# A change to a kernel

A Trainium2 kernel in Tile for eight cores. Each change is traced through the code before it is run; then its result is given, and at the end why.

## The inputs

From the reference program:

~~~python
kernel_name = 'mk_seq_preln_d1_jaxref_r4_edf942'
_drawn_inputs = setup_float32
def setup_float32(seed: int=0):
    np.random.seed(seed)
    _w = jnp.asarray
    def _L0_attn_setup():
        import jax, jax.numpy as jnp
        import numpy as np
        import math
        B, S, D = (8, 512, 256)
        def _trunc_normal(key, shape, fan_in, fan_out):
            std = math.sqrt(2.0 / (fan_in + fan_out))
            return jax.random.truncated_normal(key, -3.0, 3.0, shape, jnp.float32) * std
        key = jax.random.key(0)
        kx, kq, kk, kv, ko = jax.random.split(key, 5)
        return {'in_features': jax.random.normal(kx, (B, S, D), jnp.float32), 'Wq': _trunc_normal(kq, (D, D), D, D), 'Wk': _trunc_normal(kk, (D, D), D, D), 'Wv': _trunc_normal(kv, (D, D), D, D), 'Wo': _trunc_normal(ko, (D, D), D, D)}
    _L0_attn_in = _L0_attn_setup()
    def _L0_ffn_setup():
        import jax, jax.numpy as jnp
        import numpy as np
        E = 8
        D = 256
        H = 512
        TOP_K = 2
        key = jax.random.key(0)
        k_x, k_g, k_w1, k_w2 = jax.random.split(key, 4)
        B, S = (4, 512)
        inp = {'input': jax.random.normal(k_x, (B, S, D), dtype=jnp.float32), 'Wg': jax.random.normal(k_g, (D, E), dtype=jnp.float32) * 0.02, 'W1': jax.random.normal(k_w1, (E, D, H), dtype=jnp.float32) * 0.02, 'b1': jnp.zeros((E, H), dtype=jnp.float32), 'W2': jax.random.normal(k_w2, (E, H, D), dtype=jnp.float32) * 0.02, 'b2': jnp.zeros((E, D), dtype=jnp.float32)}
        return inp
    _L0_ffn_in = _L0_ffn_setup()
    _d = {'L0_attn_in_features': _L0_attn_in['in_features'], 'L0_attn_Wq': _L0_attn_in['Wq'], 'L0_attn_Wk': _L0_attn_in['Wk'], 'L0_attn_Wv': _L0_attn_in['Wv'], 'L0_attn_Wo': _L0_attn_in['Wo'], 'L0_ffn_Wg': _L0_ffn_in['Wg'], 'L0_ffn_W1': _L0_ffn_in['W1'], 'L0_ffn_b1': _L0_ffn_in['b1'], 'L0_ffn_W2': _L0_ffn_in['W2'], 'L0_ffn_b2': _L0_ffn_in['b2']}
    _x0 = _d['L0_attn_in_features']
    _d['L0_attn_in_features'] = jax.random.normal(jax.random.fold_in(jax.random.key(0), 1), (1, 4096, 256), dtype=_x0.dtype)
    del _x0
    return _d
def setup_float32(seed=0):
    import zlib
    import numpy as np
    out = dict(_drawn_inputs(seed))
    spreads = {'L0_ffn_b1': (0.0, 0.365), 'L0_ffn_b2': (0.0, 0.1)}
    factors = {}
    for name, (base, spread) in spreads.items():
        noise = np.random.default_rng([zlib.crc32(name.encode()), seed]).standard_normal(out[name].shape)
        drawn = base * np.exp(spread * noise) if base else spread * noise
        out[name] = jnp.asarray(drawn.astype(out[name].dtype))
    for name, factor in factors.items():
        out[name] = (out[name] * factor).astype(out[name].dtype)
    return out
def setup_inputs():
    return {k: jnp.asarray(v).astype(jnp.bfloat16) for k, v in setup_float32(0).items()}
~~~

## The kernel

This version passes the check below.

~~~python
import contextlib
import ml_dtypes
import numpy as np
import concourse.bass as bass
import concourse.tile as tile
from concourse import bass_isa, mybir
BF = mybir.dt.bfloat16
F32 = mybir.dt.float32
I32 = mybir.dt.int32
U32 = mybir.dt.uint32
ACT = mybir.ActivationFunctionType
ALU = mybir.AluOpType
AX = mybir.AxisListType
EPS = 1e-5
SCALE = 1.0 / 16.0
CAP = 56
BOUND = 70.0
def input_shard_spec():
    return {}
def kernel(tc, ins, outs):
    nc = tc.nc
    x = ins["L0_attn_in_features"][0]
    out = outs[0][0]
    pid = nc.sync.partition_id()
    p = np.arange(128)[:, None]
    mask_np = np.stack([(8 * (p % 16) + p // 16 <= 8 * np.arange(16)[None, :] + c) for c in range(8)])
    mask_tab = nc.inline_tensor(mask_np.astype(ml_dtypes.bfloat16), name="mask_tab")
    cb_np = np.concatenate(
        [
            np.eye(128),
            (p < np.arange(128)[None, :]).astype(np.float64),
            np.broadcast_to(np.arange(1, CAP + 1)[None, :], (128, CAP)),
            np.broadcast_to(np.arange(8)[None, :], (128, 8)),
        ],
        axis=1,
    )
    cb_tab = nc.inline_tensor(cb_np.astype(ml_dtypes.bfloat16), name="cb_tab")
    st = contextlib.ExitStack()
    with st:
        const = st.enter_context(tc.sbuf_pool(name="const", bufs=1))
        work = st.enter_context(tc.sbuf_pool(name="work", bufs=3))
        ptp = st.enter_context(tc.sbuf_pool(name="ptp", bufs=4))
        ps_s = st.enter_context(tc.psum_pool(name="ps_s", bufs=3))
        ps_o = st.enter_context(tc.psum_pool(name="ps_o", bufs=1))
        ps_t = st.enter_context(tc.psum_pool(name="ps_t", bufs=3))
        xq = const.tile([128, 4, 256], BF, name="xq")
        xqv = x.rearrange("(j p c) d -> p j c d", p=128, c=8)
        for js in (slice(0, 1), slice(1, 4)):
            nc.sync.dma_start(out=xq[:, js].unsqueeze(2), in_=xqv[:, js, bass.ds(pid, 1), :])
        EN = mybir.EngineType
        order = tc.manual_schedule(engines={EN.PE, EN.Pool})
        order.__enter__()
        start = tc.manual_schedule(engines={EN.PE, EN.Pool, EN.DVE, EN.Activation})
        start.__enter__()
        epst = const.tile([128, 1], F32, name="epst")
        nc.vector.memset(epst[:], EPS)
        nc.scalar.preload_act_table_set("natural_log_exp_and_others")
        cb = const.tile([128, 128 + 128 + CAP + 8], BF, name="cb")
        nc.scalar.dma_start(out=cb[:], in_=cb_tab[:, :])
        wts = {n: const.tile([128, 2, 256], BF, name=n) for n in ("Wq", "Wk", "Wv", "Wo")}
        def load_w(eng, n):
            eng.dma_start(out=wts[n][:], in_=ins["L0_attn_" + n].rearrange("(t p) d -> p t d", p=128))
        load_w(nc.scalar, "Wq")
        load_w(nc.scalar, "Wk")
        mask = const.tile([128, 16], BF, name="mask")
        nc.sync.dma_start(out=mask[:], in_=mask_tab[bass.ds(pid, 1), :, :].rearrange("o p i -> (o p) i"))
        ident = cb[:, 0:128]
        upper = cb[:, 128:256]
        iota_c = cb[:, 256:256 + CAP]
        iota8 = cb[:, 256 + CAP:264 + CAP]
        wg = const.tile([128, 2, 8], BF, name="wg")
        nc.sync.dma_start(out=wg[:], in_=ins["L0_ffn_Wg"].rearrange("(t p) e -> p t e", p=128))
        b1r = const.tile([32, 128], BF, name="b1r")
        nc.sync.dma_start(out=b1r[:], in_=ins["L0_ffn_b1"].rearrange("e (t p) -> (e t) p", p=128))
        load_w(nc.sync, "Wv")
        load_w(nc.sync, "Wo")
        w1 = const.tile([128, 8, 2, 512], BF, name="w1")
        w2 = const.tile([128, 8, 4, 256], BF, name="w2")
        w1v = ins["L0_ffn_W1"].rearrange("e (t p) h -> p e t h", p=128)
        w2v = ins["L0_ffn_W2"].rearrange("e (t p) d -> p e t d", p=128)
        xnq = [const.tile([128, 256], BF, name="xnq%d" % j) for j in range(4)]
        xnqT = [const.tile([128, 16, 2, 8], BF, name="xnqT%d" % j) for j in range(4)]
        vn = [const.tile([128, 8, 256], BF, name="vn%d" % j) for j in range(4)]
        xnT = [const.tile([128, 8, 256], BF, name="xnT%d" % j) for j in range(4)]
        qT = [const.tile([128, 2, 256], BF, name="qT%d" % h) for h in range(2)]
        res = [const.tile([128, 256], BF, name="res%d" % j) for j in range(4)]
        late = [const.tile([128, 8, 256], BF, name="late%d" % j) for j in range(4)]
        flags = const.tile([1, 8, 8], F32, name="flags")
        every = [const.tile([128, 8, 256], BF, name="every%d" % j) for j in range(4)]
        cc = st.enter_context(tc.collective(replica_groups=[list(range(8))], shared_outs=[v[:] for v in vn + xnT + every + late + [flags]], sems=17))
        def rsqrt(y, v, n):
            ve = work.tile([128, n], F32, name="nv%d" % n)
            nc.scalar.activation(ve[:], v, ACT.Ln, bias=epst[:])
            nc.scalar.activation(y, ve[:], ACT.Exp, scale=-0.5)
        def ln(dst, src, js):
            n = len(js)
            stats = work.tile([128, n, 6], F32, name="stats%d" % n)
            mv = work.tile([128, n, 2], F32, name="mv%d" % n)
            rstd = work.tile([128, n], F32, name="rstd%d" % n)
            for i, j in enumerate(js):
                nc.vector.bn_stats(out=stats[:, i, :], in_=src(j))
                nc.vector.bn_aggr(out=mv[:, i, :], in_=stats[:, i, :])
            rsqrt(rstd[:], mv[:, :, 1], n)
            for i, j in enumerate(js):
                nc.vector.tensor_scalar(out=dst(j), in0=src(j), scalar1=mv[:, i, 0:1], scalar2=rstd[:, i:i + 1], op0=ALU.subtract, op1=ALU.mult)
        warm = const.tile([128, 512], BF, name="warm")
        nc.vector.memset(warm[:], 0.0)
        pw = ps_s.tile([128, 512], F32, name="pw", tag="s")
        def warm_up(n):
            for _ in range(n):
                nc.tensor.matmul(pw[:], lhsT=warm[:, 0:128], rhs=warm[:], start=True, stop=True)
        warm_up(6)
        stats = const.tile([128, 4, 6], F32, name="statsq")
        mv = const.tile([128, 4, 2], F32, name="mvq")
        std = const.tile([128, 4], F32, name="stdq")
        rstd = const.tile([128, 4], F32, name="rstdq")
        M = const.tile([128, 2, 256], BF, name="M")
        def stat(j):
            nc.vector.bn_stats(out=stats[:, j, :], in_=xq[:, j, :])
        def aggr(j):
            nc.vector.bn_aggr(out=mv[:, j, :], in_=stats[:, j, :])
        def root(js):
            nc.scalar.activation(std[:, js], mv[:, js, 1], ACT.Ln, bias=epst[:])
            nc.scalar.activation(rstd[:, js], std[:, js], ACT.Exp, scale=-0.5)
        def norm(j):
            nc.vector.tensor_scalar(out=xnq[j][:], in0=xq[:, j, :], scalar1=mv[:, j, 0:1], scalar2=rstd[:, j:j + 1], op0=ALU.subtract, op1=ALU.mult)
        def turn(j):
            pt = ps_t.tile([128, 2, 128], BF, name="ptq", tag="t")
            for a in range(2):
                nc.tensor.transpose(pt[:, a, :], xnq[j][:, 128 * a:128 * a + 128], ident)
            nc.vector.tensor_copy(xnqT[j][:].rearrange("p b k a -> p k a b"), pt[:].rearrange("p k (a b) -> p k a b", b=16))
            nc.vector.memset(xnq[j][:, 255:256], 1.0)
        def send_keys(j):
            inc = cc.remote_dma_broadcast_einops(xnT[j][:], xnqT[j][:].rearrange("p b k a -> p (b k a)"), remote_sem=cc.sems[j], repeat="R p f -> S p R f")
            cc.wait_inc(cc.sems[j], inc, acquire=[xnT[j][:]])
            inc = cc.remote_dma_broadcast_einops(
                vn[j][:], xnq[j][:], remote_sem=cc.sems[4 + j], repeat="R (a b) d -> S (R b) a d", sizes=dict(a=8, b=16)
            )
            cc.wait_inc(cc.sems[4 + j], inc, acquire=[vn[j][:]])
        def query(j):
            pt = ps_t.tile([128, 2, 128], F32, name="ptq2", tag="t")
            for a in range(2):
                for k in range(2):
                    nc.tensor.matmul(pt[:, a, :], lhsT=M[:, k, 128 * a:128 * a + 128], rhs=xnqT[j][:, :, k, :].rearrange("p b a -> p a b"), start=(k == 0), stop=(k == 1))
            nc.scalar.copy(qT[j // 2][:, :, 128 * (j % 2):128 * (j % 2) + 128], pt[:])
        pm_ = ps_t.tile([128, 2, 256], F32, name="pm_", tag="t")
        for a in range(2):
            for k in range(2):
                nc.tensor.matmul(pm_[:, a, :], lhsT=wts["Wq"][:, k, 128 * a:128 * a + 128], rhs=wts["Wk"][:, k, :], start=(k == 0), stop=(k == 1))
        warm_up(3)
        stat(0)
        aggr(0)
        root(slice(0, 1))
        stat(1)
        aggr(1)
        root(slice(1, 2))
        nc.scalar.copy(M[:], pm_[:])
        for j in (0, 1):
            norm(j)
        for j in (0, 1):
            turn(j)
            send_keys(j)
        query(0)
        query(1)
        stat(2)
        stat(3)
        aggr(2)
        aggr(3)
        root(slice(2, 4))
        warm_up(5)
        norm(2)
        norm(3)
        wvl = const.tile([128, 2, 1], F32, name="wvl")
        wvd = const.tile([128, 2, 256], BF, name="wvd")
        Wov = const.tile([128, 2, 257], BF, name="Wov")
        WoT = const.tile([128, 2, 256], BF, name="WoT")
        b1t = const.tile([128, 32], F32, name="b1t")
        nb1 = const.tile([128, 32], F32, name="nb1")
        def make_wov0():
            ptw = ps_t.tile([128, 2, 256], BF, name="ptw", tag="t")
            for a in range(2):
                for b in range(2):
                    nc.tensor.transpose(ptw[:, a, 128 * b:128 * b + 128], wts["Wo"][:, b, 128 * a:128 * a + 128], ident)
            nc.vector.tensor_copy(WoT[:], ptw[:])
        def make_wov1():
            pt = ps_t.tile([128, 2, 256], F32, name="ptv", tag="t")
            for a in range(2):
                for k in range(2):
                    nc.tensor.matmul(pt[:, a, :], lhsT=wvd[:, k, 128 * a:128 * a + 128], rhs=WoT[:, k, :], start=(k == 0), stop=(k == 1))
            nc.vector.tensor_copy(Wov[:, :, 0:256], pt[:])
            nc.gpsimd.memset(Wov[:, 0, 256:257], 0.0)
            nc.gpsimd.tensor_copy(Wov[:, 1, 256:257], ident[:, 127:128])
            ptb = ps_t.tile([128, 32], BF, name="ptb", tag="t")
            nc.tensor.transpose(ptb[:], b1r[:], ident[:32, :32])
            nc.vector.tensor_copy(b1t[:], ptb[:])
            nc.gpsimd.tensor_scalar(out=nb1[:], in0=b1t[:], scalar1=-1.0, scalar2=None, op0=ALU.mult)
        ones = const.tile([128, 128], BF, name="ones")
        nc.gpsimd.memset(ones[:], 1.0)
        over = const.tile([128, 36], BF, name="over")
        flag = const.tile([1, 8], F32, name="flag")
        flagf = const.tile([1, 8], F32, name="flagf")
        flagi = const.tile([1, 1], I32, name="flagi")
        def check_queries(h):
            qsq = work.tile([128, 2, 256], BF, name="qsq")
            nc.gpsimd.tensor_tensor(out=qsq[:], in0=qT[h][:], in1=qT[h][:], op=ALU.mult)
            yield
            pn = ps_t.tile([128, 2], F32, name="pn", tag="t")
            for t in range(2):
                for k in range(2):
                    nc.tensor.matmul(pn[:, t:t + 1], lhsT=qsq[:, k, 128 * t:128 * t + 128], rhs=ones[:, 0:1], start=(k == 0), stop=(k == 1))
            nc.vector.tensor_scalar(out=over[:, 2 * h:2 * h + 2], in0=pn[:], scalar1=BOUND * BOUND, scalar2=None, op0=ALU.is_gt)
            yield
        def send_flags():
            pf = ps_t.tile([128, 36], F32, name="pf", tag="t")
            nc.tensor.matmul(pf[:], lhsT=ones[:], rhs=over[:], start=True, stop=True)
            nc.vector.reduce_max(flag[:, 0:1], pf[0:1, :], axis=AX.X)
            nc.gpsimd.tensor_copy(flag[:, 1:8], flag[:, 0:1].to_broadcast([1, 7]))
            inc = cc.remote_dma_broadcast_einops(flags[:], flag[:], remote_sem=cc.sems[12], repeat="R p f -> S p R f")
            cc.wait_inc(cc.sems[12], inc, acquire=[flags[:]])
        def read_flags():
            nc.gpsimd.tensor_tensor(out=flagf[:, 0:4], in0=flags[:, 0:4, 0], in1=flags[:, 4:8, 0], op=ALU.add)
            nc.gpsimd.tensor_tensor(out=flagf[:, 4:6], in0=flagf[:, 0:2], in1=flagf[:, 2:4], op=ALU.add)
            nc.gpsimd.tensor_tensor(out=flagf[:, 6:7], in0=flagf[:, 4:5], in1=flagf[:, 5:6], op=ALU.add)
            nc.gpsimd.tensor_scalar(out=flagi[:], in0=flagf[:, 6:7], scalar1=0.0, scalar2=None, op0=ALU.is_gt)
        OT = [const.tile([128, 2, 256], BF, name="OT%d" % h) for h in range(2)]
        o = {}
        marks = {}
        def qk(h, g):
            c0 = max(0, 16 * (g - 16 * h))
            diag = g >= 16 * h
            if g == 0:
                o[h] = [ps_o.tile([128, 256], F32, name="oacc%d" % d, tag="o%d" % d) for d in range(2)]
            s = ps_s.tile([128, 2, 256], F32, name="s")
            for gi in range(2):
                a, b = divmod(g + gi, 8)
                for k in range(2):
                    mm = nc.tensor.matmul(s[:, gi, c0:], lhsT=xnT[a][:].rearrange("p r (b f) -> p (r b) f", f=16)[:, :, 8 * k + b], rhs=qT[h][:, k, c0:], start=(k == 0), stop=(k == 1))
                    marks.setdefault((h, g), mm)
            pT = ptp.tile([128, 2, 256], BF, name="pT")
            nc.scalar.activation(pT[:, :, c0:], s[:, :, c0:], ACT.Exp, scale=SCALE)
            if diag:
                for gi in range(2):
                    cs = c0 + 16 * gi
                    with tc.high_priority() if h == 1 else contextlib.nullcontext():
                        nc.vector.tensor_mul(pT[:, gi, cs:cs + 16], pT[:, gi, cs:cs + 16], mask[:])
            return pT
        def pv(h, g, pT):
            c0 = max(0, 16 * (g - 16 * h))
            diag = g >= 16 * h
            last = 14
            for gi in range(2):
                cs = c0 + (16 * gi if diag else 0)
                for d in range(2):
                    nc.tensor.matmul(o[h][d][:, cs:], lhsT=vn[(g + gi) // 8][:, (g + gi) % 8, 128 * d:128 * d + 128], rhs=pT[:, gi, cs:], start=(g + gi == 0), stop=(g == last and gi == 1))
            if g == last and h == 0:
                finish(0)
        def finish(h):
            nc.vector.tensor_copy(OT[h][:, 0, :], o[h][0][:])
            nc.scalar.copy(OT[h][:, 1, :], o[h][1][:])
        x2 = [const.tile([128, 2, 256], F32, name="x2_%d" % h) for h in range(2)]
        xn2 = [const.tile([128, 2, 256], BF, name="xn2_%d" % h) for h in range(2)]
        G = [const.tile([128, 2, 8, CAP], BF, name="G%d" % h) for h in range(2)]
        ST = [const.tile([128, 2, 4, 128], BF, name="ST%d" % h) for h in range(2)]
        Y = const.tile([128, 4, 2, 256], BF, name="Y")
        htb = [const.tile([128, 4, 2, 64], BF, name="ht%d" % i) for i in range(8)]
        Gsb = [const.tile([128, 4, 2, 64], BF, name="Gs%d" % i) for i in range(4)]
        xg = [const.tile([128, 2, 4, 4, CAP], BF, name="xg%d" % h) for h in range(2)]
        def route_stages(h):
            v = {}
            def project(t):
                v["pj", t] = pt = ps_t.tile([128, 257], F32, name="pj", tag="t")
                for k in range(2):
                    nc.tensor.matmul(pt[:], lhsT=OT[h][:, k, 128 * t:128 * t + 128], rhs=Wov[:, k, :], start=(k == 0), stop=(k == 1))
            def residual():
                rs = work.tile([128, 2], F32, name="rs")
                for t in range(2):
                    nc.vector.reciprocal(rs[:, t:t + 1], v["pj", t][:, 256:257])
                for t in range(2):
                    nc.vector.scalar_tensor_tensor(out=x2[h][:, t, :], in0=v["pj", t][:, 0:256], scalar=rs[:, t:t + 1], in1=xq[:, 2 * h + t, :], op0=ALU.mult, op1=ALU.add)
            def stats2():
                v["stats"] = work.tile([128, 2, 6], F32, name="stats2")
                v["mv"] = work.tile([128, 2, 2], F32, name="mv2")
                for t in range(2):
                    nc.vector.bn_stats(out=v["stats"][:, t, :], in_=x2[h][:, t, :])
                for t in range(2):
                    nc.vector.bn_aggr(out=v["mv"][:, t, :], in_=v["stats"][:, t, :])
                v["rstd"] = work.tile([128, 2], F32, name="rstd2")
                rsqrt(v["rstd"][:], v["mv"][:, :, 1], 2)
            def norm2():
                for t in range(2):
                    nc.vector.tensor_scalar(out=xn2[h][:, t, :], in0=x2[h][:, t, :], scalar1=v["mv"][:, t, 0:1], scalar2=v["rstd"][:, t:t + 1], op0=ALU.subtract, op1=ALU.mult)
            def transposes():
                pt = ps_t.tile([128, 2, 2, 128], BF, name="ptx", tag="t")
                for t in range(2):
                    for k in range(2):
                        nc.tensor.transpose(pt[:, k, t, :], xn2[h][:, t, 128 * k:128 * k + 128], ident)
                v["xT"] = work.tile([128, 2, 2, 128], BF, name="xT")
                (nc.scalar.copy if h else nc.vector.tensor_copy)(v["xT"][:], pt[:])
            def logits():
                pl = ps_t.tile([128, 2, 8], F32, name="pl", tag="t")
                for t in range(2):
                    for k in range(2):
                        nc.tensor.matmul(pl[:, t, :], lhsT=v["xT"][:, k, t, :], rhs=wg[:, k, :], start=(k == 0), stop=(k == 1))
                lg = pl
                v["lg"] = lg
            def choose():
                lg = v["lg"]
                m8 = work.tile([128, 2, 8], F32, name="m8")
                i8 = work.tile([128, 2, 8], U32, name="i8")
                for t in range(2):
                    nc.vector.max(out=m8[:, t, :], in_=lg[:, t, :])
                for t in range(2):
                    nc.vector.max_index(out=i8[:, t, :], in_max=m8[:, t, :], in_values=lg[:, t, :])
                oh = work.tile([128, 2, 2, 8], F32, name="oh")
                nc.vector.tensor_tensor(
                    out=oh[:], in0=iota8.unsqueeze(1).unsqueeze(1).to_broadcast([128, 2, 2, 8]), in1=i8[:, :, 0:2].unsqueeze(3).to_broadcast([128, 2, 2, 8]), op=ALU.is_equal
                )
                mk = work.tile([128, 2, 8], BF, name="mk")
                nc.vector.tensor_add(mk[:], oh[:, :, 0, :], oh[:, :, 1, :])
                v.update(m8=m8, oh=oh, mk=mk)
            def slots():
                v["pp"] = ps_t.tile([128, 2, 8], F32, name="pp", tag="t")
                nc.tensor.matmul(v["pp"][:], lhsT=upper, rhs=v["mk"][:], start=True, stop=True)
            def place():
                pp = v["pp"]
                pm = work.tile([128, 2, 8], BF, name="pm")
                nc.vector.scalar_tensor_tensor(out=pm[:], in0=pp[:], scalar=1.0, in1=v["mk"][:], op0=ALU.add, op1=ALU.mult)
                nc.gpsimd.tensor_scalar(out=over[:, 4 + 16 * h:20 + 16 * h], in0=pm[:].rearrange("p t e -> p (t e)"), scalar1=float(CAP), scalar2=None, op0=ALU.is_gt)
                for t in range(2):
                    nc.vector.tensor_tensor(out=G[h][:, t], in0=iota_c.unsqueeze(1).to_broadcast([128, 8, CAP]), in1=pm[:, t].unsqueeze(2).to_broadcast([128, 8, CAP]), op=ALU.is_equal)
            def soft():
                m8, oh = v["m8"], v["oh"]
                dl = work.tile([128, 2], F32, name="dl")
                nc.vector.tensor_sub(dl[:], m8[:, :, 1], m8[:, :, 0])
                z = work.tile([128, 2], F32, name="z")
                nc.scalar.activation(z[:], dl[:], ACT.Exp)
                s1 = work.tile([128, 2], F32, name="s1")
                s2 = work.tile([128, 2], F32, name="s2")
                nc.vector.tensor_scalar(out=s1[:], in0=z[:], scalar1=1.0, scalar2=None, op0=ALU.add)
                nc.vector.reciprocal(s1[:], s1[:])
                nc.vector.tensor_mul(s2[:], s1[:], z[:])
                v.update(s1=s1, s2=s2)
            def scores():
                oh = v["oh"]
                scb = work.tile([128, 2, 8], BF, name="scb")
                sa = work.tile([128, 2, 8], F32, name="sa")
                sb = work.tile([128, 2, 8], F32, name="sb")
                nc.gpsimd.tensor_tensor(out=sa[:], in0=oh[:, :, 0, :], in1=v["s1"][:].unsqueeze(2).to_broadcast([128, 2, 8]), op=ALU.mult)
                nc.gpsimd.tensor_tensor(out=sb[:], in0=oh[:, :, 1, :], in1=v["s2"][:].unsqueeze(2).to_broadcast([128, 2, 8]), op=ALU.mult)
                nc.gpsimd.tensor_tensor(out=scb[:], in0=sa[:], in1=sb[:], op=ALU.add)
                v["scb"] = scb
                v["Gs"] = []
                for t in range(2):
                    Gs = Gsb[2 * h + t]
                    Gv = G[h][:, t].rearrange("p (k u) c -> p k u c", u=2)
                    sv = scb[:, t].rearrange("p (k u) -> p k u", u=2)
                    for u in range(2):
                        nc.gpsimd.tensor_tensor(out=Gs[:, :, u ^ t, 0:CAP], in0=Gv[:, :, u, :], in1=sv[:, :, u:u + 1].to_broadcast([128, 4, CAP]), op=ALU.mult)
                        nc.gpsimd.tensor_copy(Gs[:, :, u ^ t, CAP:CAP + 2], sv[:, :, u:u + 1].to_broadcast([128, 4, 2]))
                    v["Gs"].append(Gs)
            def gather(t):
                for k in range(2):
                    v["pg", t, k] = pg = ps_s.tile([128, 4, 2, CAP], F32, name="pg", tag="s")
                    nc.tensor.matmul(pg[:], lhsT=xn2[h][:, t, 128 * k:128 * k + 128], rhs=G[h][:, t], start=True, stop=True)
            def take(t):
                for k in range(2):
                    dst = xg[h][:, k, :, 0:4:3, :] if t == 0 else xg[h][:, k, :, 1:3, :]
                    (nc.vector.tensor_copy if k == 0 and (t or not h) else nc.scalar.copy)(dst, v["pg", t, k][:])
            def scatter(t):
                ptS = ps_t.tile([128, 4, 128], BF, name="ptS", tag="t")
                for k in range(4):
                    nc.tensor.transpose(ptS[:, k, :], v["Gs"][t][:, k].rearrange("p u c -> p (u c)"), ident)
                v["ptS", t] = ptS
            def store(t):
                nc.scalar.copy(ST[h][:, t], v["ptS", t][:])
            return v, dict(
                project=project, residual=residual, stats=stats2, norm=norm2, transposes=transposes, logits=logits, choose=choose,
                slots=slots, place=place, soft=soft, scores=scores, gather=gather, take=take, scatter=scatter, store=store,
            )
        po, hts, pys = {}, {}, {}
        for z in htb + Gsb:
            nc.gpsimd.memset(z[:], 0.0)
        nc.gpsimd.memset(Y[:], 0.0)
        b2v = ins["L0_ffn_b2"].rearrange("(o k t) d -> o k t d", o=1, t=2)
        for t in range(2):
            nc.sync.dma_start(out=Y[64 * t + CAP + 1:64 * t + CAP + 2, :, 0, :], in_=b2v[:, :, t, :])
            nc.sync.dma_start(out=Y[64 * t + CAP + 1:64 * t + CAP + 2, :, 1, :], in_=b2v[:, :, 1 - t, :])
        def up(i):
            h, e = divmod(i, 8)
            k, u = divmod(e, 2)
            ht = htb[e]
            ph = ps_s.tile([128, 4, 2, CAP], F32, name="ph", tag="s")
            for m in range(4):
                for d in range(2):
                    nc.tensor.matmul(ph[:, m], lhsT=w1[:, e, d, 128 * m:128 * m + 128], rhs=xg[h][:, d, k, 2 * u:2 * u + 2, :], start=(d == 0), stop=(d == 1))
            hts[i] = ht, ph
        def relu(i):
            e = i % 8
            ht, ph = hts[i]
            nc.vector.tensor_tensor(out=ht[:, :, :, 0:CAP], in0=ph[:], in1=nb1[:, 4 * e:4 * e + 4].unsqueeze(2).unsqueeze(3).to_broadcast([128, 4, 2, CAP]), op=ALU.max)
        def b1_slots():
            for e in range(8):
                nc.gpsimd.tensor_copy(htb[e][:, :, :, CAP:CAP + 1], b1t[:, 4 * e:4 * e + 4].unsqueeze(2).unsqueeze(3).to_broadcast([128, 4, 2, 1]))
        def down(i):
            h, e = divmod(i, 8)
            k, u = divmod(e, 2)
            py = ps_t.tile([128, 256], F32, name="py", tag="t")
            for m in range(4):
                nc.tensor.matmul(py[:], lhsT=hts[i][0][:, m].rearrange("p t c -> p (t c)"), rhs=w2[:, e, m, :], start=(m == 0), stop=(m == 3))
            pys[i] = py
        def evict(i):
            k, u = divmod(i % 8, 2)
            py = pys[i]
            nc.scalar.copy(Y[0:CAP + 1, k, u, :], py[0:CAP + 1, :])
            nc.scalar.copy(Y[64:65 + CAP, k, 1 - u, :], py[64:65 + CAP, :])
        def combine(h, k):
            if k == 0:
                po[h] = [ps_o.tile([128, 256], F32, name="po%d" % t, tag="o%d" % t) for t in range(2)]
            for t in range(2):
                nc.tensor.matmul(po[h][t][:], lhsT=ST[h][:, t, k, :], rhs=Y[:, k, t, :], start=(k == 0), stop=(k == 3))
            if k == 3:
                for t in range(2):
                    j = 2 * h + t
                    nc.vector.tensor_add(res[j][:], po[h][t][:], x2[h][:, t, :])
                    inc = cc.remote_dma_broadcast_einops(every[j][:], res[j][:], remote_sem=cc.sems[8 + j], repeat="R p d -> S p R d")
                    cc.wait_inc(cc.sems[8 + j], inc, acquire=[every[j][:]])
                    nc.sync.dma_start(out=ov[j], in_=every[j][:])
        ov = out.rearrange("(j p c) d -> j p c d", p=128, c=8)
        pairs = [(0, g) for g in range(0, 16, 2)] + [(1, g) for g in (0, 2, 4, 16, 6, 18, 8, 20, 10, 22, 24, 12, 26, 28, 30, 14)]
        rA = route_stages(0)[1]
        rB = route_stages(1)[1]
        ops = dict(finish=finish, up=up, relu=relu, down=down, evict=evict, combine=combine, send_flags=send_flags, read_flags=read_flags)
        ops.update(("A" + n, f) for n, f in rA.items())
        ops.update(("B" + n, f) for n, f in rB.items())
        def steps_of(text):
            for one in text.replace("\n", ",").split(","):
                if one.strip():
                    n, *a = one.split()
                    yield n, *map(int, a)
        def run(text):
            for n, *a in steps_of(text):
                ops[n](*a)
        def load_experts():
            for e in range(8):
                for dd in (nc.sync.dma_start(out=w1[:, e], in_=w1v[:, e]), nc.sync.dma_start(out=w2[:, e], in_=w2v[:, e])):
                    tc.add_manual_dep(dd.ins, marks[(1, 6)].ins.name, mybir.DependencyInfo(mybir.DependencyClass.Sync, mybir.DependencyReason.DATA), reason="weights after the exchange")
        chk = [check_queries(h) for h in range(2)]
        hooks = {
            1: [lambda: query(2), lambda: query(3)], 3: [make_wov0], 5: [make_wov1], 6: [lambda: next(chk[0])], 7: [lambda: next(chk[1]), b1_slots], 11: [lambda: next(chk[0]), lambda: next(chk[1])],
            8: [lambda: run("Aproject 0, Aproject 1, Aresidual, Astats, Anorm")],
            12: [lambda: run("Atransposes")], 13: [lambda: run("Alogits, Achoose")],
            15: [lambda: run("Aslots, Aplace, Asoft, Ascores")], 16: [load_experts],
            17: [lambda: run("Agather 0, Atake 0")], 18: [lambda: run("Agather 1, Atake 1")],
        }
        LOOK = 3
        pts = {i: qk(*pairs[i]) for i in range(LOOK)}
        for j in (2, 3):
            turn(j)
            send_keys(j)
        nc.vector.tensor_copy(wvl[:], wts["Wv"][:, :, 255:256])
        for k in range(2):
            nc.vector.tensor_scalar(out=wvd[:, k, :], in0=wts["Wv"][:, k, :], scalar1=wvl[:, k, :], scalar2=None, op0=ALU.subtract)
        for i in range(len(pairs)):
            if i + LOOK < len(pairs):
                pts[i + LOOK] = qk(*pairs[i + LOOK])
            pv(*pairs[i], pts.pop(i))
            for f in hooks.get(i, []):
                f()
            if i == 1:
                start.__exit__(None, None, None)
        tail = tc.manual_schedule(engines={EN.PE, EN.Pool, EN.DVE, EN.Activation})
        tail.__enter__()
        run("""
            finish 1
            up 0, relu 0, Bproject 0, Bproject 1, Bresidual
            up 1, Ascatter 0, Astore 0, relu 1, down 0, evict 0, Ascatter 1, Bstats, Astore 1
            up 2, relu 2, Bnorm, down 1, evict 1
            up 3, relu 3, down 2, evict 2, combine 0 0, Btransposes
            up 4, relu 4, down 3, evict 3, Blogits, Bchoose
            up 5, relu 5, down 4, evict 4, combine 0 1, Bslots, Bplace
            up 6, relu 6, down 5, evict 5, Bsoft, Bscores, Bgather 0, Btake 0
            up 7, relu 7, Bgather 1, Btake 1, down 6, evict 6, combine 0 2, down 7, evict 7
            up 8, relu 8, combine 0 3, up 9, relu 9, Bscatter 0, Bstore 0, down 8, evict 8, Bscatter 1, Bstore 1
            up 10, relu 10, down 9, evict 9, send_flags
            up 11, relu 11, down 10, evict 10, combine 1 0
            up 12, relu 12, down 11, evict 11
            up 13, relu 13, down 12, evict 12, combine 1 1, read_flags
            up 14, relu 14, down 13, evict 13
            up 15, relu 15, down 14, evict 14, combine 1 2, down 15, evict 15, combine 1 3
        """)
        tail.__exit__(None, None, None)
        order.__exit__(None, None, None)
        def safe_half(h, sl, sl1):
            mneg = sl1.tile([128, 16], F32, name="mneg")
            nc.vector.tensor_scalar(out=mneg[:], in0=mask[:], scalar1=1.0, scalar2=1e30, op0=ALU.subtract, op1=ALU.mult)
            mx = sl1.tile([128, 256], F32, name="mx")
            mall = sl1.tile([128, 256], F32, name="mall")
            oo = [ps_o.tile([128, 256], F32, name="so%d" % d, tag="o%d" % d) for d in range(2)]
            def masked(g):
                c0 = max(0, 16 * (g - 16 * h))
                a, b = divmod(g, 8)
                s = ps_s.tile([128, 256], F32, name="sx", tag="s")
                for k in range(2):
                    nc.tensor.matmul(s[:, c0:], lhsT=xnT[a][:].rearrange("p r (b f) -> p (r b) f", f=16)[:, :, 8 * k + b], rhs=qT[h][:, k, c0:], start=(k == 0), stop=(k == 1))
                sd = sl.tile([128, 256], F32, name="sd")
                nc.vector.tensor_copy(sd[:, c0:], s[:, c0:])
                if g >= 16 * h:
                    nc.vector.tensor_add(sd[:, c0:c0 + 16], sd[:, c0:c0 + 16], mneg[:])
                return c0, sd
            last = 16 * h + 15
            for g in range(last + 1):
                c0, sd = masked(g)
                if g == 0:
                    nc.vector.tensor_copy(mx[:], sd[:])
                else:
                    nc.vector.tensor_max(mx[:, c0:], mx[:, c0:], sd[:, c0:])
            nc.gpsimd.partition_all_reduce(mall[:], mx[:], 128, bass_isa.ReduceOp.max)
            for g in range(last + 1):
                c0, sd = masked(g)
                nc.vector.tensor_sub(sd[:, c0:], sd[:, c0:], mall[:, c0:])
                pT = sl.tile([128, 256], BF, name="pTx")
                nc.scalar.activation(pT[:, c0:], sd[:, c0:], ACT.Exp, scale=SCALE)
                for d in range(2):
                    nc.tensor.matmul(oo[d][:, c0:], lhsT=vn[g // 8][:, g % 8, 128 * d:128 * d + 128], rhs=pT[:, c0:], start=(g == 0), stop=(g == last))
            for d in range(2):
                nc.vector.tensor_copy(OT[h][:, d, :], oo[d][:])
            v, r = route_stages(h)
            for n, *a in steps_of("project 0,project 1,residual,stats,norm,transposes,logits,choose,slots,place,soft,scores"):
                r[n](*a)
            pts = ps_t.tile([8, 2, 128], BF, name="ptsx", tag="t")
            for t in range(2):
                nc.tensor.transpose(pts[:, t, :], v["scb"][:, t, :], ident)
            b2 = sl1.tile([8, 256], BF, name="b2")
            nc.sync.dma_start(out=b2[:], in_=ins["L0_ffn_b2"][:, :])
            scT = sl1.tile([8, 2, 128], BF, name="scT")
            nc.vector.tensor_copy(scT[:], pts[:])
            scf = sl1.tile([128, 2, 8], F32, name="scf")
            nc.vector.tensor_copy(scf[:], v["scb"][:])
            for t in range(2):
                pb = ps_t.tile([128, 256], F32, name="pb", tag="t")
                nc.tensor.matmul(pb[:], lhsT=scT[:, t, :], rhs=b2[:], start=True, stop=True)
                nc.vector.tensor_add(x2[h][:, t, :], x2[h][:, t, :], pb[:])
            for e in range(8):
                ht = sl.tile([128, 4, 256], BF, name="htx")
                for m in range(4):
                    ph = ps_s.tile([128, 256], F32, name="phx", tag="s")
                    for d in range(2):
                        nc.tensor.matmul(ph[:], lhsT=w1[:, e, d, 128 * m:128 * m + 128], rhs=v["xT"][:, d].rearrange("p t q -> p (t q)"), start=(d == 0), stop=(d == 1))
                    nc.scalar.activation(ht[:, m, :], ph[:], ACT.Relu, bias=b1t[:, 4 * e + m:4 * e + m + 1])
                for t in range(2):
                    py = ps_t.tile([128, 256], F32, name="pyx", tag="t")
                    for m in range(4):
                        nc.tensor.matmul(py[:], lhsT=ht[:, m, 128 * t:128 * t + 128], rhs=w2[:, e, m, :], start=(m == 0), stop=(m == 3))
                    nc.vector.scalar_tensor_tensor(out=x2[h][:, t, :], in0=py[:], scalar=scf[:, t, e:e + 1], in1=x2[h][:, t, :], op0=ALU.mult, op1=ALU.add)
            for t in range(2):
                j = 2 * h + t
                rx = sl1.tile([128, 256], BF, name="rx%d" % t)
                nc.vector.tensor_copy(rx[:], x2[h][:, t, :])
                inc = cc.remote_dma_broadcast_einops(late[j][:], rx[:], remote_sem=cc.sems[13 + j], repeat="R p d -> S p R d")
                cc.wait_inc(cc.sems[13 + j], inc, acquire=[late[j][:]])
                nc.sync.dma_start(out=ov[j], in_=late[j][:])
        unsafe = nc.values_load(flagi[:], min_val=0, max_val=1)
        with tc.If(unsafe == 1):
            with tc.sbuf_pool(name="sl", bufs=3) as sl, tc.sbuf_pool(name="sl1", bufs=1) as sl1:
                for h in range(2):
                    safe_half(h, sl, sl1)
~~~

## The check

Each version is built for the chip and then run in the instruction-level simulator with its race detector on. The run must end, and the outputs must be finite and agree with the reference within bounds. A version can fail by a data race, a semaphore race, a deadlock, NaN or inf, wrong values, a read of memory that it has not written, or a refusal by the build. The simulator fills memory that was never written with NaN and refuses most reads of bytes that still belong to an earlier tile. Tile gives a tile its slot at its first write; tiles of one tag take their slots in the order in which the code first writes them, while other ready work may be reordered; a deadlock over slots is found when the kernel is built. The race detector takes semaphore waits and drains, with what follows from them, as order. Queue order serves between TensorE's matmuls and transposes, except in the row-tile case below; on another engine it does not order a compute instruction's write after an earlier compute instruction's read, whatever the distance. It also counts as data races, when nothing orders them, two engines on one PSUM bank and 32-partition quadrant, reads included; two matmuls from different row tiles of one tiling mode into one bank and quadrant; and two Pool instructions in which different Q7 cores both read or both write the same 16 partitions, the cores being counted from each operand's start partition. A wait on an engine's compute instruction covers its earlier compute instructions. Most reads of SBUF or PSUM bytes last written under another tensor's name are refused, padding included.

## Change 1, to the kernel above

~~~diff
--- before.py
+++ after.py
@@ -295,7 +295,7 @@
                     for k in range(2):
                         nc.tensor.transpose(pt[:, k, t, :], xn2[h][:, t, 128 * k:128 * k + 128], ident)
                 v["xT"] = work.tile([128, 2, 2, 128], BF, name="xT")
-                (nc.scalar.copy if h else nc.vector.tensor_copy)(v["xT"][:], pt[:])
+                nc.vector.tensor_copy(v["xT"][:], pt[:])
             def logits():
                 pl = ps_t.tile([128, 2, 8], F32, name="pl", tag="t")
                 for t in range(2):
@@ -329,11 +329,14 @@
                 for t in range(2):
                     nc.vector.tensor_tensor(out=G[h][:, t], in0=iota_c.unsqueeze(1).to_broadcast([128, 8, CAP]), in1=pm[:, t].unsqueeze(2).to_broadcast([128, 8, CAP]), op=ALU.is_equal)
             def soft():
-                m8, oh = v["m8"], v["oh"]
+                m8 = v["m8"]
                 dl = work.tile([128, 2], F32, name="dl")
                 nc.vector.tensor_sub(dl[:], m8[:, :, 1], m8[:, :, 0])
                 z = work.tile([128, 2], F32, name="z")
                 nc.scalar.activation(z[:], dl[:], ACT.Exp)
+                v["z"] = z
+            def norm_soft():
+                z = v["z"]
                 s1 = work.tile([128, 2], F32, name="s1")
                 s2 = work.tile([128, 2], F32, name="s2")
                 nc.vector.tensor_scalar(out=s1[:], in0=z[:], scalar1=1.0, scalar2=None, op0=ALU.add)
@@ -360,7 +363,8 @@
                     v["Gs"].append(Gs)
             def gather(t):
                 for k in range(2):
-                    v["pg", t, k] = pg = ps_s.tile([128, 4, 2, CAP], F32, name="pg", tag="s")
+                    early = h and not t
+                    v["pg", t, k] = pg = (ps_t if early else ps_s).tile([128, 4, 2, CAP], F32, name="pgt" if early else "pg", tag="t" if early else "s")
                     nc.tensor.matmul(pg[:], lhsT=xn2[h][:, t, 128 * k:128 * k + 128], rhs=G[h][:, t], start=True, stop=True)
             def take(t):
                 for k in range(2):
@@ -375,7 +379,7 @@
                 nc.scalar.copy(ST[h][:, t], v["ptS", t][:])
             return v, dict(
                 project=project, residual=residual, stats=stats2, norm=norm2, transposes=transposes, logits=logits, choose=choose,
-                slots=slots, place=place, soft=soft, scores=scores, gather=gather, take=take, scatter=scatter, store=store,
+                slots=slots, place=place, soft=soft, norm_soft=norm_soft, scores=scores, gather=gather, take=take, scatter=scatter, store=store,
             )
         po, hts, pys = {}, {}, {}
         for z in htb + Gsb:
@@ -449,8 +453,8 @@
             1: [lambda: query(2), lambda: query(3)], 3: [make_wov0], 5: [make_wov1], 6: [lambda: next(chk[0])], 7: [lambda: next(chk[1]), b1_slots], 11: [lambda: next(chk[0]), lambda: next(chk[1])],
             8: [lambda: run("Aproject 0, Aproject 1, Aresidual, Astats, Anorm")],
             12: [lambda: run("Atransposes")], 13: [lambda: run("Alogits, Achoose")],
-            15: [lambda: run("Aslots, Aplace, Asoft, Ascores")], 16: [load_experts],
-            17: [lambda: run("Agather 0, Atake 0")], 18: [lambda: run("Agather 1, Atake 1")],
+            15: [lambda: run("Asoft, Aslots, Anorm_soft, Ascores, Aplace")], 16: [load_experts],
+            17: [lambda: run("Agather 0, Atake 0")], 18: [lambda: run("Agather 1, Atake 1")], 22: [lambda: up(0)],
         }
         LOOK = 3
         pts = {i: qk(*pairs[i]) for i in range(LOOK)}
@@ -471,17 +475,16 @@
         tail = tc.manual_schedule(engines={EN.PE, EN.Pool, EN.DVE, EN.Activation})
         tail.__enter__()
         run("""
-            finish 1
-            up 0, relu 0, Bproject 0, Bproject 1, Bresidual
-            up 1, Ascatter 0, Astore 0, relu 1, down 0, evict 0, Ascatter 1, Bstats, Astore 1
-            up 2, relu 2, Bnorm, down 1, evict 1
-            up 3, relu 3, down 2, evict 2, combine 0 0, Btransposes
-            up 4, relu 4, down 3, evict 3, Blogits, Bchoose
-            up 5, relu 5, down 4, evict 4, combine 0 1, Bslots, Bplace
-            up 6, relu 6, down 5, evict 5, Bsoft, Bscores, Bgather 0, Btake 0
-            up 7, relu 7, Bgather 1, Btake 1, down 6, evict 6, combine 0 2, down 7, evict 7
-            up 8, relu 8, combine 0 3, up 9, relu 9, Bscatter 0, Bstore 0, down 8, evict 8, Bscatter 1, Bstore 1
-            up 10, relu 10, down 9, evict 9, send_flags
+            relu 0, finish 1, up 1, relu 1, Bproject 0, Bproject 1, Bresidual, down 0, evict 0, Ascatter 0, Astore 0
+            up 2, Bstats, relu 2, down 1, evict 1, Ascatter 1, Astore 1, Bnorm
+            up 3, relu 3, down 2, evict 2, Btransposes
+            up 4, relu 4, combine 0 0, down 3, evict 3, Blogits, Bchoose, Bsoft
+            up 5, relu 5, down 4, evict 4, Bslots, Bplace, combine 0 1
+            up 6, relu 6, Bnorm_soft, Bscores, down 5, evict 5, Bgather 0, Btake 0
+            up 7, Bgather 1, Btake 1, relu 7, down 6, evict 6
+            up 8, relu 8, down 7, evict 7, combine 0 2
+            up 9, relu 9, down 8, evict 8, combine 0 3
+            up 10, relu 10, Bscatter 0, Bstore 0, down 9, evict 9, Bscatter 1, Bstore 1, send_flags
             up 11, relu 11, down 10, evict 10, combine 1 0
             up 12, relu 12, down 11, evict 11
             up 13, relu 13, down 12, evict 12, combine 1 1, read_flags
@@ -525,7 +528,7 @@
             for d in range(2):
                 nc.vector.tensor_copy(OT[h][:, d, :], oo[d][:])
             v, r = route_stages(h)
-            for n, *a in steps_of("project 0,project 1,residual,stats,norm,transposes,logits,choose,slots,place,soft,scores"):
+            for n, *a in steps_of("project 0,project 1,residual,stats,norm,transposes,logits,choose,slots,place,soft,norm_soft,scores"):
                 r[n](*a)
             pts = ps_t.tile([8, 2, 128], BF, name="ptsx", tag="t")
             for t in range(2):
~~~

### Trace

1. Hunks in order.
 (a) `transposes`: the PSUM to SBUF copy of `ptx` into `xT` is always on Vector; tag "t", work tag xT.
 (b) `soft` is split: `soft` makes `dl` and `z` and stores `v["z"]`; `norm_soft` makes `s1` and `s2`.
 (c) `gather`: for h=1, t=0 the `pg` tiles come from `ps_t`, tag "t", instead of `ps_s`, tag "s".
 (d) The dictionary gains `norm_soft`.
 (e) Hook 15 becomes `Asoft, Aslots, Anorm_soft, Ascores, Aplace`, and hook 22 gains `up(0)`.
 (f) The tail text is reordered: steps for `relu 0`, `finish 1`, the B stages, the scatters and combines.
 (g) The safe path calls `soft,norm_soft,scores`.

2. Copy of `ptx`. `nc.vector.tensor_copy(v["xT"][:], pt[:])` reads bf16 from PSUM and writes bf16 to SBUF. The Trainium skill's PSUM page lets VectorE read PSUM at any dtype, so the operand is legal. In the main path the reader is `logits` on PE, traced afterwards. Closed.

3. The split of `soft`. Does every caller still produce `s1` and `s2` before `scores`? Half A: `Asoft`, then `Anorm_soft`, then `Ascores`. Half B: `Bsoft` in row 4, `Bnorm_soft, Bscores` in row 6. Safe path: `soft,norm_soft,scores`. `Asoft` needs `m8`, which `choose` made in hook 13. `z` is a work tile of 3 buffers, and the next tile of that name comes only with half B. The removed `oh` binding in `soft` was unused, and `scores` binds its own. Closed by `z = v["z"]` at the head of `norm_soft`.

4. PSUM space and tag "t" with the new `pgt` tiles. A tile is [128,4,2,56] F32, 448 × 4 = 1792 bytes, one bank. Banks: `ps_s` 3, `ps_o` tags o0 and o1 2, `ps_t` 3; total 8, unchanged. Live count in tag "t" in row 6: `down 5, evict 5` opens and closes `py`, then `Bgather 0` opens two, then `Btake 0` reads both. At most two are live against three slots. Closed.

5. Tag "s" around `up(0)` in hook 22. `pairs` holds 8 entries for h=0 and 16 for h=1, 24 in all, indices 0 to 23. With `LOOK = 3` the last `qk` is index 23, issued at i=20. So at i=22 no later score tile needs a slot; `ph` takes the slot of an earlier score tile once its Exp has read it. Then `relu 0` is first in the tail and releases `ph`. Its inputs: `xg[0]` from `Atake 0` and `Atake 1` in hooks 17 and 18; `w1` from `load_experts` in hook 16, whose anchor `marks[(1, 6)]` is index 12, issued at i=9. Closed.

6. Tag "s" in row 7: `up 7` opens one `ph`, `Bgather 1` opens two `pg`, `Btake 1` reads those two, then `relu 7` reads the first. Three live on three slots, and `up 8` follows after all are read. Tight but no wait on a later instruction.

7. Hook 15 by hand. Old order: `Aslots, Aplace, Asoft, Ascores`. New order: soft, slots, norm_soft, scores, place. What does `scores` read? `Gv = G[h][:, t].rearrange("p (k u) c -> p k u c", u=2)`, and then `nc.gpsimd.tensor_tensor(out=Gs[:, :, u ^ t, 0:CAP], in0=Gv[:, :, u, :], ...)`. So it reads `G[0]`, both t, all 8 × 56 columns.

8. Who writes `G[0]` before that? The only writer of `G[h]` is in `place`: `nc.vector.tensor_tensor(out=G[h][:, t], in0=iota_c..., op=ALU.is_equal)`. The initial clearing loop is `for z in htb + Gsb:` plus `Y`; `G` is not among them. `G[h]` is declared once, `const.tile([128, 2, 8, CAP], BF, name="G%d" % h)`, with no memset. In the main path `place` for half 0 is called only in hook 15, now after `scores`.

9. Could the scheduler swap them so that the write comes first? Tile derives dependencies from the order in which the code traces accesses. `scores` is traced first, so the later write by `place` is at most a write after a read, which keeps it behind. Pool is also in the manual schedule `order`, and `place` itself has a Pool instruction, `over`, after the scores. No semaphore makes the read wait for the write. `G` has no slot either when it is read, since a slot comes at the first write.

10. Trip by trip: t=0, u=0 reads `G[0]` columns of experts 0, 2, 4, 6 with no earlier writer; t=0, u=1 the others; t=1 the same on the second half. All four multiplications meet unwritten bytes. If the bytes had been read, they would be NaN, and `Gsb`, `ST` and the combine would carry it; but the read itself comes first. `Agather` in hooks 17 and 18 comes after `place`, so only `scores` is hit.

11. Half B: row 5 has `Bslots, Bplace`, row 6 `Bnorm_soft, Bscores`, so `G[1]` is written in time. The safe path lists `place` before `scores`. Only A is affected.

12. The rest of the tail. `finish 1` precedes `Bproject`. `Ascatter 0, Astore 0` and `Ascatter 1, Astore 1` precede `combine 0 0` in row 4. `combine 0 0` needs evicts 0 and 1, traced in rows 1 and 2; `combine 0 1` in row 5 needs 2 and 3; `combine 0 2` in row 8 needs 4 and 5; `combine 0 3` in row 9 needs 6 and 7. `evict 8` overwrites `Y[:, 0]` after `combine 0 0`. `relu 8` rewrites `htb[0]` long after `down 0`. `po` takes tags o0 and o1 after `finish 1` read them. `send_flags` follows both `place` calls. Closed.

13. Forecast. The one fault is step 8: half A's `scores` reads `G[0]` before any instruction writes it, on every schedule. It should surface as a read of never-written memory. The less likely forms are a build that finds no slot for the read (a cycle with the later write) or NaN reported downstream.

Verdict before the run: it reads memory that it has not written, or goes out of bounds (chance of passing: 3 in 100).

### Result

The version read memory that it had not written, or went out of bounds.

~~~text
concourse.bass_interp.WorkerFailure: Worker process crashed during simulation: 1 (exit code 1), 2 (exit code 1), 3 (exit code 1), 4 (exit code 1), 5 (exit code 1), 6 (exit code 1), 7 (exit code 1)
Worker 1 raised RuntimeError: Attempt to read data for sbuf tensor G0_270 (id: 72) accessed memory that's uninitialized
(The other workers' errors are in this exception's `raised`, and on stderr.)
~~~

## Trying a fix

Step 8 found the fault. `G0_270` in the message is `G[0]`, named "G%d" % h; worker 1 stopped there, and the failure lists workers 1 to 7. Hook 15 alone needs repair: `Aplace` must come before `Ascores`, with the split of soft and norm_soft kept.

~~~diff
--- before.py
+++ after.py
@@ -454,5 +454,5 @@
             8: [lambda: run("Aproject 0, Aproject 1, Aresidual, Astats, Anorm")],
             12: [lambda: run("Atransposes")], 13: [lambda: run("Alogits, Achoose")],
-            15: [lambda: run("Asoft, Aslots, Anorm_soft, Ascores, Aplace")], 16: [load_experts],
+            15: [lambda: run("Asoft, Aslots, Aplace, Anorm_soft, Ascores")], 16: [load_experts],
             17: [lambda: run("Agather 0, Atake 0")], 18: [lambda: run("Agather 1, Atake 1")], 22: [lambda: up(0)],
         }
~~~

With `Aplace` traced before `Ascores`, each read of `G[0]` depends on a written tile, and Pool again does `over` before the scores. `pp` still closes in `place`; `z` stays live in one of three work slots. The remaining risk is a second fault in the reordered tail that the crash hid: row 7 fills all three slots of tag "s", and row 6 holds two `pgt` tiles in tag "t". Both counts fit, so a pass is likely. Chance of passing: 92 in 100.

The patched version passed the check.

The pass confirms that placing `Aplace` before `Ascores` cures the fault, and it bears out the reordered tail, the "t" tiles and hook 22 together; no hunk was run alone, and the patched version was not run on a chip. The patch keeps the split and `Asoft` first. It gives up tracing `Anorm_soft` ahead of `Aplace`, which the fault did not require. The code shows no other place to mend.

## Why change 1 failed

The deciding rule is the check's: most reads of memory that nothing has written are refused, a `tensor_tensor`'s among them. Dependencies follow the order in which the code traces accesses, so a later write is only held behind the read. Before change 1, `Aslots, Aplace, Asoft, Ascores` protected the same `scores` lines.

A chip would be harmed too (not run): `scores` would use whatever those bytes hold.

The trace in hindsight. Steps 7 and 8 decided it, and both hold.

Step 5 likely goes wrong in "`ph` takes the slot of an earlier score tile once its Exp has read it". Counting tag "s" backwards from `up(0)`: `qk` index 23 at i=20, index 22 at i=19, then the second `pg` of `Agather 1` at i=18. If the three slots are released in the order of the first writes, `ph` follows that `pg`, which `Atake 1` releases. The conclusion that no later score tile needs a slot stands.

Neither of step 13's less likely forms came about: the program was built, and the simulator refused the read itself. Step 9's remark that `G` has no slot at the read follows the check's rule on slots; the message neither confirms nor refutes it, and shows only that the build did not stop there. The pass of the patched version agrees with steps 4, 6 and 12, which found no fault in the "t" tiles, row 7 and the rest of the tail.

To carry over. When a change reorders named stages in a schedule string, list for each stage the buffers it reads and find each one's first writer in the new order, above all for tiles that no memset initializes.
